# A change to a kernel

A Trainium2 kernel in raw Bass. Each change is traced through the code before it is run; then its result is given, and at the end why.

## The inputs

The reference program's inputs, by name, type and shape:

~~~text
x: float32 [3125, 128]
src: int32 [53125]
dst: int32 [53125]
edge_attr_128: float32 [53125, 128]
edge_type_32: int32 [53125]
edge_weight1: float32 [53125, 1]
L0_gnn_weight: float32 [8, 128, 128]
L0_gnn_w_comp: float32 [32, 8]
L0_gnn_bias_param: float32 [128]
L1_gnn_eps: float32 [1]
L1_gnn_W1: float32 [128, 256]
L1_gnn_b1: float32 [256]
L1_gnn_gamma: float32 [256]
L1_gnn_beta: float32 [256]
L1_gnn_W2: float32 [256, 128]
L1_gnn_b2: float32 [128]
~~~

## The kernel

This version passes the check below. Parts that the changes do not touch are left out, as marked.

~~~python
from contextlib import ExitStack
import concourse.bass as bass
from concourse import mybir
F32 = mybir.dt.float32
F16 = mybir.dt.float16
BF16 = mybir.dt.bfloat16
I32 = mybir.dt.int32
ALU = mybir.AluOpType
ACT = mybir.ActivationFunctionType
AX_X = mybir.AxisListType.X
AX_XY = mybir.AxisListType.XY
ENGINE = mybir.EngineType
P = 128
WIN = 20
FRONT = 12
SHIFT = 5
BACK = WIN - SHIFT
GROUP = 8
UNIT = 2
RING = 4
PAIR = 2
KEYRING = 6
# ... lines 23 to 28 stand in the diff
BN_EPS = 1e-5
def gnn_resnorm_kernel(nc, x, src, dst, edge_attr, etype, norm, weight, w_comp, bias0,
                       eps, w1, b1, gamma, beta, w2, b2, out):
    N, F = x.shape
    E = src.shape[0]
    B = weight.shape[0]
    R = w_comp.shape[0]
    H = w1.shape[1]
    assert F == P and H == 2 * P and R == 32
    T = -(-E // P)
    U = T // UNIT
    GU = GROUP // UNIT
    COUPLES = U // 2
    FRESH = E - (T - 1) * P
    TQ = T // 4
    assert T == 4 * TQ and T % (GROUP * RING) == 0 and 0 < FRESH <= P
    GROUPS = T // GROUP
    NP = N + WIN - 1
    WIDE = 125
    WIDES = -(-N // WIDE)
    assert WIDES * WIDE <= NP and 4 * WIDE <= 512
    CHUNKS = N // CHUNK
    REST = N - CHUNKS * CHUNK
    CT = CHUNK // P
    assert CHUNKS % 2 == 0 and 0 < REST <= P
    QUADS = TQ // 4
    STEPS = QUADS // 2
    EVEN = N // 16 * 16
    MOST = TQ // 16 * 16
    assert TQ == 8 * STEPS and 0 < MOST < TQ - 1 and EVEN < N and 32 * B <= 512
    HIGHS = -(-N // P)
    KEYS = HIGHS * WIN
    FAR = 4096.0
    PAIRS = GROUPS // PAIR
    BLOCKS = PAIRS // BLOCK
    PITCH = HIGHS * BACK + 1
    assert SHIFT <= FRONT <= BACK and PITCH % 2 == 0
    assert PAIR * GROUP * P <= 2048 and KEYS <= 512 and FAR > KEYS and BLOCKS % 2 == 1
    PU = PAIR * GU
    RU = RING * GU
    assert T == U * UNIT and 4 % UNIT == 0
    assert GROUPS == PAIR * PAIRS and PAIRS == BLOCK * BLOCKS and RING == PAIR * BLOCK and BLOCK * SPREAD <= 512
    assert U % 2 == 0 and GU == 4 and 2 * (B + 1) * WIN <= 512
    LOOPED = CHUNKS - 1
# ... lines 73 to 75 left out
    def counted(u):
        return max(0, min(U, 5 * (u + 1) // 4))
    def store_step(p):
        couple = min(w for w in range(COUPLES + 1) if counted(2 * w - 1) >= (p + 1) * PU)
        return couple // 2
    FIRST = [-(-(done_unit(k) + 4) // 2) * 2 for k in range(LOOPED)]
    BACK_AT, ROOT_AT, TURN_AT, KEEP_AT = 6, 11, 15, 16
    STRIDE = done_unit(1) - done_unit(0)
    assert FIRST[-1] + 20 < U and all(done_unit(k) == done_unit(0) + k * STRIDE for k in range(LOOPED))
    NEARS, FARS, COEFS = 2, 2, 5
    RUN_TILES = CT * SPREAD
    FREE_COEF = -(-RUN_TILES // (GROUP * B))
    LEAD = 3
    def split_step(k):
        return (FIRST[k] // 2 + 9) // 2
    def block_step(b):
        return store_step(BLOCK * b + BLOCK - 1) + 2
    def places_for(chunks):
        places = [(i, split_step(chunks - 1)) for i in range(NEARS)]
        places += [(NEARS + i, split_step(2)) for i in range(FARS)]
        if chunks == 1:
            places = [(NEARS + FARS + i, (i + 1) * FREE_COEF - 2) for i in range(COEFS)] + places
        return places
    def plan_runs():
        runs, reached, used = [], [0] * BLOCKS, {}
        for w in range(COUPLES):
            held = any(first - 2 <= 2 * w + 1 <= first + KEEP_AT + 1 for first in FIRST)
            ready = sum(2 * w >= first + KEEP_AT + 2 for first in FIRST)
            best = max((min(2, ready - reached[b]) if w >= 2 * block_step(b) + 5 else 0, -b) for b in range(BLOCKS))
            if held and w % 2:
                continue
            for chunks in range(best[0], 0, -1):
                b = -best[1]
                steps = [(max(opens, -(-used.get(place, 0) // 2), block_step(b)), i, place)
                         for i, (place, opens) in enumerate(places_for(chunks))]
                step, _, place = min(steps)
                if 2 * step + 2 + LEAD <= w:
                    runs.append((w, b, reached[b], reached[b] + chunks, place, step))
                    reached[b] += chunks
                    used[place] = w
                    break
        return runs, reached
    RUNS, REACHED = plan_runs()
    NRUNS = len(RUNS)
    RUN_AT = {run[0]: n for n, run in enumerate(RUNS)}
    LAST_RUNS = [(b, REACHED[b] * CT) for b in range(BLOCKS)]
    FILLS = [(b, first, LOOPED * CT) for b, first in LAST_RUNS if first < LOOPED * CT]
    LOAD_ORDER = [b for b, _, _ in FILLS] + [b for b in range(BLOCKS) if REACHED[b] == LOOPED]
    FINALS = FILLS + [(b, LOOPED * CT, HIGHS) for b in range(BLOCKS)]
    FINAL_BANKS = (7, 3, 4, 6, 5, 1)
    LATE_CHUNKS = ((CHUNKS - 1, CHUNK), (CHUNKS, REST))
    ALL_CHUNKS = tuple((k, CHUNK) for k in range(CHUNKS)) + ((CHUNKS, REST),)
    OUT_BANKS = (4, 5, 6, 7, 2, 3, 0)
    SHARED = (2, 4)
    def run_bank(n):
        return 6 + (RUNS[n][0] + 1) % 2
    def runs_before(w):
# ... lines 133 to 139 stand in the diff
        def sb(name, shape, dt=F32):
            return ctx.enter_context(nc.sbuf_tensor(name, shape, dt))
        def sem(name):
            return ctx.enter_context(nc.semaphore(name))
        attrs = sb("attrs", [P, 2 * GROUP, F])
        weighted_flat = sb("weighted", [P, 2 * GROUP * B * WIN])
        WIDTHS, STARTS, KEY_WIDTHS = (WIN, BACK), (0, SHIFT), (FRONT, BACK)
        HALF = GROUP // 2
        def weighted_tiles(s, i):
            lo = s * HALF * B * sum(WIDTHS) + i * HALF * B * WIDTHS[0]
            return weighted_flat[:, lo:lo + HALF * B * WIDTHS[i]].rearrange("p (t b n) -> p t b n", b=B, n=WIDTHS[i])
        rows_a = attrs[0:TQ, :, :].rearrange("p (i q) f -> p i q f", q=4)
        rows_b = weighted_flat[0:TQ, :].rearrange("p (i q f) -> p i q f", q=4, f=F)
        src_rows, high_rows, dst_rows = rows_a[:, 0].bitcast(I32), rows_a[:, 1].bitcast(I32), rows_a[:, 2].bitcast(I32)
        srcf_rows, dstf_rows, rel_rows, norm_rows, key_rows = rows_a[:, 3], rows_b[:, 0], rows_b[:, 1], rows_b[:, 2], rows_b[:, 3]
        base_col = sb("base_col", [TQ, 2])
        start_col = sb("start_col", [TQ, 4])
        reach_col = sb("reach_col", [TQ, 2, 4])
        beyond = sb("beyond", [TQ, 8])
        ones_col = sb("ones_col", [TQ, 1])
        high_col = sb("high_col", [TQ, 2])
        src_i = sb("src_i", [P, T], I32)
        rel_t = sb("rel_t", [P, T])
        norm_t = sb("norm_t", [P, T])
        key_t = sb("key_t", [P, T])
        base_row = sb("base_row", [1, GROUPS, 2, GU], I32)
        extremes = sb("extremes", [1, 1])
        wide_flag = sb("wide_flag", [1, 1], I32)
        coef = sb("coef", [P, T, B])
        coef_flat = coef[:, :, :].rearrange("p t b -> p (t b)")
        adj_flat = sb("adj_flat", [P, 2 * HIGHS * SPREAD], F16)
        assert 2 * HIGHS * SPREAD >= 20 * P + 2 * T + 32 * TQ
        adj_ring = adj_flat[:, 0:2 * HIGHS * SPREAD].rearrange("p (s n) -> p s n", s=2)
        assert B * WIDE <= B * F
        dst_t = adj_flat[:, 20 * P:20 * P + 2 * T].bitcast(F32)
        quad_hot = adj_flat[:, 0:16 * P].bitcast(BF16).rearrange("p (s e) -> p s e", s=4)
        quad_rows = adj_flat[0:TQ, 20 * P + 2 * T:20 * P + 2 * T + 32 * TQ]
# ... lines 177 to 183 stand in the diff
        etype_hot_flat = sb("etype_hot", [P, 26 * P])
        assert 26 * P >= N and 52 * P >= KEYRING * UNIT * PITCH
        relation_col = sb("relation_col", [P, 1])
        comp_diag = sb("comp_diag", [P, 4, B])
        comp_left = sb("comp_left", [P, 4, B])
        comp_parts = sb("comp_parts", [P, 3, 4 * B], BF16)
        ident = sb("ident", [P, P])
        ident16 = sb("ident16", [P, P], F16)
        iota_key = sb("iota_key", [P, PITCH], F16)
        iota_win = sb("iota_win", [P, WIN])
        iota_wide = sb("iota_wide", [P, WIDE])
        wide_starts = sb("wide_starts", [P, WIDES])
        iota_col = sb("iota_col", [P, 1])
        own_col = sb("own_col", [P, 1])
        zero_col = sb("zero_col", [P, 1])
        ln_eps_col = sb("ln_eps_col", [P, 1])
        bias0_col = sb("bias0_col", [P, 1])
        b1_col = sb("b1_col", [P, 2])
        gamma_col = sb("gamma_col", [P, 2])
        beta_col = sb("beta_col", [P, 2])
        b2_col = sb("b2_col", [P, 1])
        eps_col = sb("eps_col", [P, 1])
        one_eps = sb("one_eps", [P, 1])
        sums_flat = sb("sums_flat", [P, (B + 1) * NP + SPREAD])
        sums = sums_flat[:, 0:(B + 1) * NP].rearrange("p (b n) -> p b n", n=NP)
        key_hot = etype_hot_flat[:, 0:KEYRING * UNIT * PITCH // 2].bitcast(F16).rearrange("p (s t n) -> p s t n", t=UNIT, n=PITCH)
        x1_t = sums[:, B - 1, 0:N]
        gathered_flat = sb("gathered_flat", [P, RING * GROUP * (F + P // 2)])
        gathered = gathered_flat[:, 0:RING * GROUP * F].rearrange("p (t f) -> p t f", f=F)
        LOW_AT = KEYRING * UNIT * PITCH // 2
        assert LOW_AT + KEYRING * UNIT * P // 2 <= 26 * P
        low_hot = etype_hot_flat[:, LOW_AT:LOW_AT + KEYRING * UNIT * P // 2].bitcast(F16) \
            .rearrange("p (s t n) -> p s t n", t=UNIT, n=P)
        LOW = RING * GROUP * F
        W_AT = LOW + T
        SIDE_AT = W_AT + B * F
        OUT_AT = SIDE_AT + SIDES * HIGHS // 2 + 1
        assert OUT_AT + 2 * H <= RING * GROUP * (F + P // 2)
        low_t = gathered_flat[:, LOW:LOW + T]
        w_base = gathered_flat[:, W_AT:W_AT + B * F].rearrange("p (b o) -> p b o", b=B)
        side = gathered_flat[:, SIDE_AT:SIDE_AT + SIDES * HIGHS // 2].bitcast(F16).rearrange("p (s h) -> p s h", h=HIGHS)
        w1_sb = gathered_flat[:, OUT_AT:OUT_AT + H]
        w2_sb = gathered_flat[:, OUT_AT + H:OUT_AT + 2 * H].rearrange("p (j o) -> p j o", j=2)
        src_slots = sb("src_slots", [P, RING * GROUP], I32)
        hot_flat = sb("hot", [P, 2 * GROUP * WIN])
# ... lines 229 to 236 left out
        out_stage = gathered_flat[:, 0:HIGHS * F].rearrange("p (t f) -> p t f", f=F)
        x_stage = gathered_flat[:, HIGHS * F:HIGHS * F + 2 * CHUNK].rearrange("p (s t f) -> p s t f", s=2, f=F)
# ... lines 239 to 247 left out
        def sums_rows(r, first, tiles):
            return sums[:, 3 + 2 * r:5 + 2 * r, first:first + tiles * SPREAD // 2].bitcast(F16)
        def flat_rows(flat, first, tiles):
            return flat[:, first:first + BLOCK * tiles * SPREAD // 2].bitcast(F16).rearrange("p (g n) -> p g n", g=BLOCK)
        LAST_TILES = HIGHS - (LOOPED - 1) * CT
        RUN_WIDTH, LAST_WIDTH = 2 * CT * SPREAD // 2, LAST_TILES * SPREAD // 2
        assert RUN_WIDTH <= 2 * CHUNK and 2 * RUN_WIDTH <= 3 * CHUNK
        assert all(first >= HIGHS - LAST_TILES for _, first in LAST_RUNS) and len(LAST_RUNS) == 13
        assert 2 * RUN_WIDTH + 2 * LAST_WIDTH <= LOOPED * CHUNK and LAST_WIDTH <= 2 * RUN_WIDTH
        assert 4 * LAST_WIDTH <= T * B and COEFS * RUN_TILES <= T * B
        assert 6 * LAST_WIDTH <= RING * GROUP * F and 2 * LAST_WIDTH <= 2 * GROUP * B * WIN
# ... lines 259 to 263 left out
        def last_buffer(b):
            tiles, place = HIGHS - LAST_RUNS[b][1], LOAD_ORDER.index(b)
# ... lines 266 to 288 left out
        def unit_psum(u):
            return psum[:, u // 2 % 3, u % 2 * (B + 1) * WIN:(u % 2 + 1) * (B + 1) * WIN].rearrange("p (b n) -> p b n", n=WIN)
# ... lines 291 to 294 left out
        def adj_counts(u):
            return adj_psum(u).rearrange("p (h n) -> p h n", n=WIN)
        def pair_counts(p):
            return adj_ring[:, p % 2, :].rearrange("p (h n) -> p h n", n=SPREAD)
# ... lines 299 to 339 left out
        adj_zeroed = sem("adj_zeroed")
        counts_copied = sem("counts_copied")
        counts_added = sem("counts_added")
        adj_out = [sem(f"adj_out{i}") for i in range(2)]
# ... lines 344 to 435 left out
        def _(sp):
            for s in range(2):
                sp.sem_inc(x1_out[s], 16)
            def load_rows(rows, ap, signal, spare=None):
# ... lines 440 to 447 left out
                else:
                    sp.dma_start(rows[TQ - 1:TQ, 3, P - FRESH:P],
                                 ap[E - FRESH:E].rearrange("(t e) -> t e", t=1)).then_inc(signal, 16)
                    sp.dma_start(rows[TQ - 1:TQ, 3, 0:P - FRESH].unsqueeze(2), spare).then_inc(signal, 16)
            load_rows(src_rows, src, src_in)
            load_rows(dst_rows, dst, rows_in, dst[E - FRESH:E - FRESH + 1].partition_broadcast(P - FRESH).unsqueeze(0))
# ... lines 454 to 463 left out
            with sp.If(wide < 1):
                def load_attrs(g):
                    if g >= 2:
                        sp.wait_ge(sums_mm, (g - 1) * GU // 2)
                    lo = g % 2 * GROUP
                    own = GROUP - 1 if g + 1 == GROUPS else GROUP
                    sp.dma_start(attrs[:, lo:lo + own, :],
                                 attr_tiles[:, g * GROUP:g * GROUP + own, :]).then_inc(attrs_in[g % 2], 16)
                    if own < GROUP:
                        sp.dma_start(attrs[:, lo + own, :], edge_attr[last_edges, :]).then_inc(attrs_in[g % 2], 16)
                def store_adjacency(p):
                    sp.wait_ge(counts_added, (p + 1) * (PU - 1))
                    sp.dma_start(adjacency[:, p:p + 1, :].rearrange("p g n -> p (g n)"),
                                 adj_ring[:, p % 2, :]).then_inc(adj_out[p % 2], 16)
                def load_rows_of_x(k):
                    if k < LOOPED:
                        sp.wait_ge(bases_mm, k + 1)
                    else:
                        sp.wait_ge(sums_mm, COUPLES - GU // 2)
# ... lines 483 to 487 left out
                def counts_of(b, first, last):
                    return adjacency[:, b * BLOCK:(b + 1) * BLOCK, first * SPREAD:last * SPREAD]
                def stored(b):
                    for i in range(2):
                        sp.wait_ge(adj_out[i], 16 * (b + 1))
# ... lines 493 to 506 left out
                def load_last(b):
                    place = LOAD_ORDER.index(b)
                    stored(b)
                    if place < 4:
                        sp.wait_ge(x1_back, LOOPED)
                        sp.wait_ge(parts_ready, LOOPED)
# ... lines 513 to 517 left out
                    elif place == 12:
                        sp.wait_ge(counts_mm, U)
                    else:
                        sp.wait_ge(sums_mm, COUPLES)
                    sp.dma_start(last_buffer(b), counts_of(b, LAST_RUNS[b][1], HIGHS)).then_inc(last_in[place], 16)
                load_attrs(0)
                load_attrs(1)
                for g in range(GROUPS):
                    for p in range(PAIRS):
# ... lines 527 to 533 left out
                    for k in range(LOOPED):
                        if g == (FIRST[k] + 3) // GU:
# ... lines 536 to 571 left out
            def store_out(k, n):
                if k in SHARED:
                    sp.wait_ge(out_shared, CT * (SHARED.index(k) + 1))
                else:
                    sp.wait_ge(out_ready, sum(len(tiles_of(size)) for c, size in ALL_CHUNKS[:k + 1] if c not in SHARED))
# ... lines 577 to 582 left out
        def _(pool):
# ... lines 584 to 589 left out
            nc.gpsimd.iota(iota_win[:, :], [[1, WIN]], base=0, channel_multiplier=0, **IMPRECISE).then_inc(const_ready, 1)
# ... lines 591 to 599 left out
            nc.gpsimd.memset(zero_col[:, :], 0.0).then_inc(const_ready, 1)
            nc.gpsimd.memset(ln_eps_col[:, :], LN_EPS).then_inc(const_ready, 1)
            def gather_unit(u):
                if u >= RU + 4:
                    pool.wait_ge(added, u - RU - 2)
                for t in range(u * UNIT, (u + 1) * UNIT):
                    if u >= RU:
                        pool.wait_ge(tiles_read, t - RU * UNIT + 1)
                    pool.indirect_dma_start(
                        gathered[:, t % (RING * GROUP), :], None, x[:, :],
# ... lines 610 to 613 left out
                    pool.wait_ge(coef_mm, QUADS * (u + 1 - RU // 2) // (RU // 2))
                gather_unit(u)
            wide = read_flag(pool, ENGINE.Pool)
            with pool.If(wide < 1):
                for u in range(RU, U):
                    gather_unit(u)
            with pool.Else():
                for s in range(RU):
                    pool.wait_ge(gather_in[s], 16 * UNIT)
                for r, table in enumerate((x, x1_table)):
                    if r == 1:
                        pool.wait_ge(x1_out[0], 16 * (CHUNKS // 2 + 2))
                        pool.wait_ge(x1_out[1], 16 * (CHUNKS // 2 + 1))
                    with pool.Fori(0, T) as t:
                        wait_alone(pool, wide_slot[r], t + 1)
                        pool.indirect_dma_start(
                            gathered[:, 0, :], None, table[:, :],
                            bass.IndirectOffsetOnAxis(src_slots[:, 0:1], 0)).then_inc(wide_gather[r], 16)
        @block.scalar
        def _(act):
            act.sem_inc(agg_relu, 2)
            act.sem_inc(x1_t_ready, 2)
            act.sem_inc(hidden_ready, 4)
            act.wait_ge(const_ready, 2)
            nc.scalar.activation(quad_rows.rearrange("p (t r) -> p t r", r=32),
                                 ident[0:TQ, 0:TQ].unsqueeze(2).to_broadcast([TQ, TQ, 32]), ACT.Copy).then_inc(quads_ready, 1)
            act.wait_ge(const_ready, 13)
            cut, total = 4 * NP, (B + 1) * NP + SPREAD
            nc.scalar.activation(sums_flat[:, 0:cut], zero_col[:, 0:1].to_broadcast([P, cut]),
                                 ACT.Copy).then_inc(zeroed, 1)
            act.dma_start(bias0_col[:, :], bias0.rearrange("(p a) -> p a", a=1)).then_inc(weights_in, 16)
            act.dma_start(b2_col[:, :], b2.rearrange("(p a) -> p a", a=1)).then_inc(weights_in, 16)
            for col, vec in ((b1_col, b1), (gamma_col, gamma), (beta_col, beta)):
                for j in range(2):
                    act.dma_start(col[:, j:j + 1],
                                  vec[j * P:(j + 1) * P].rearrange("(p a) -> p a", a=1)).then_inc(weights_in, 16)
            act.dma_start(eps_col[:, :], eps.partition_broadcast(P)).then_inc(weights_in, 16)
            act.dma_start(w_base, weight.rearrange("b i o -> i b o")).then_inc(weights_in, 16)
            act.dma_start(w1_sb, w1[:, :]).then_inc(weights_in, 16)
            act.dma_start(w2_sb, w2.rearrange("(j p) o -> p j o", p=P)).then_inc(weights_in, 16)
            act.wait_ge(low_ready, 1)
            act.wait_ge(turned, 1)
            nc.scalar.activation(key_t[:, :], psum[:, 3, 0:T], ACT.Copy).then_inc(cols_copied, 1)
            nc.scalar.activation(dst_t[:, :], psum[:, 2, 0:T], ACT.Copy).then_inc(cols_copied, 1)
# ... lines 658 to 669 stand in the diff
                    offsets = nc.values_load_multi_w_load_instructions(
                        base_row[0:1, u // GU, 1, :], engines=(ENGINE.Activation,), min_val=0, max_val=SPREAD - WIN,
                        skip_runtime_bounds_check_because="the flag says so")[1]
                    places[:] = offsets
                counts, target = adj_counts(u), pair_counts(p)
                if j == 0:
                    act.wait_ge(adj_zeroed, p + 1)
                else:
                    act.wait_ge(counts_copied, u)
                    if u > SIDES:
                        act.wait_ge(counts_added, (u - SIDES) - (u - SIDES) // PU)
                act.wait_ge(counts_mm, u + 1)
                if j == 0:
                    nc.scalar.activation(target[:, :, 0:WIN], counts, ACT.Copy).then_inc(counts_copied, 1)
                else:
                    nc.scalar.activation(side[:, u % SIDES, :].unsqueeze(2), counts[:, :, 0:1],
                                         ACT.Copy).then_inc(side_ready, 1)
                    nc.scalar.activation(target[:, :, bass.ds(places[u % GU] + 1, WIN - 1)], counts[:, :, 1:WIN],
                                         ACT.Copy).then_inc(counts_copied, 1)
            def keep_agg(k, n):
                act.wait_ge(bases_mm, k + 1)
                nc.scalar.activation(chunk_row(0, k)[:, 0:n], psum[:, chunk_bank(k), 0:n], ACT.Relu,
                                     bias=bias0_col[:, 0:1]).then_inc(agg_kept, 1)
            def chunk_deviations(k, n):
                c, rows = len(tiles_of(n)), min(n, P)
                act.wait_ge(st_var, k * CT + c)
                nc.scalar.activation(ln_std[0:rows, k % 2, 0:c], ln_mv[0:rows, k % 2, 0:c, 1], ACT.Sqrt,
                                     bias=ln_eps_col[0:rows, 0:1]).then_inc(st_std, 1)
            def keep_x1_columns(k, n):
                act.wait_ge(x1_back, k + 1)
                nc.scalar.activation(x1_t[:, k * CHUNK:k * CHUNK + n], psum[:, chunk_bank(k), 0:n],
                                     ACT.Copy).then_inc(x1_kept, 1)
            places = [None] * GU
# ... lines 703 to 719 stand in the diff
                        if u == FIRST[k] + ROOT_AT:
                            chunk_deviations(k, CHUNK)
                        if u == FIRST[k] + KEEP_AT:
                            keep_x1_columns(k, CHUNK)
                for k, n in LATE_CHUNKS:
                    keep_agg(k, n)
                for k, n in LATE_CHUNKS:
                    chunk_deviations(k, n)
                for k, n in LATE_CHUNKS:
                    keep_x1_columns(k, n)
            def wide_slots(r):
                for s in range(RU):
                    act.wait_ge(gather_in[s], 16 * UNIT)
                with act.Fori(0, T) as t:
                    act.wait_ge(wide_tile[r], t + 1)
                    nc.scalar.activation(src_slots[:, 0:1], src_i[:, bass.ds(t, 1)], ACT.Copy).then_inc(wide_slot[r], 1)
            def relu_agg(k, s, n):
                act.wait_ge(agg_mm, k + 1)
                act.wait_ge(agg_turned, k + 1)
                nc.scalar.activation(layer_stage[:, s, 0:n], psum[:, s, 0:n], ACT.Relu,
                                     bias=bias0_col[:, 0:1]).then_inc(agg_relu, 1)
            def deviations(r):
                def stage(k, s, n):
                    c, rows = len(tiles_of(n)), min(n, P)
                    act.wait_ge(ln_var[r], k * CT + c)
                    nc.scalar.activation(ln_std[0:rows, s, 0:c], ln_mv[0:rows, s, 0:c, 1], ACT.Sqrt,
                                         bias=ln_eps_col[0:rows, 0:1]).then_inc(ln_std_ready[r], 1)
                return stage
            def keep_x1(k, s, n):
                act.wait_ge(x1_turned, k + 3)
                nc.scalar.activation(x1_t[:, span(k, n)], psum[:, 4 + s, 0:n], ACT.Copy).then_inc(x1_t_ready, 1)
            with act.If(wide > 0):
                wide_slots(0)
                act.wait_ge(round_done[0], 1)
                act.wait_ge(weights_in, 16 * 12)
                chunk_pipeline(act, relu_agg, deviations(0), keep_x1)
                wide_slots(1)
            act.wait_ge(weights_in, 16 * 12)
            def keep_hidden(k, s, n):
                act.wait_ge(hidden_mm, k + 1)
                for j in range(2):
                    nc.scalar.activation(hidden[:, j, span(k, n)], psum[:, 2 * s + j, 0:n], ACT.Identity,
                                         bias=b1_col[:, j:j + 1]).then_inc(hidden_ready, 1)
            chunk_pipeline(act, keep_hidden)
# ... lines 764 to 786 left out
        def _(pe):
# ... lines 788 to 804 left out
            for place, col in ((0, base_col), (U, high_col)):
                unit_rows = psum[0:1, 4, place:place + U].rearrange("p (t h) -> p h t", h=2)
# ... lines 807 to 819 left out
            nc.tensor.matmul(psum[0:1, 4, 2 * U:2 * U + 8], ones_col[:, :], beyond[:, :],
# ... lines 821 to 843 left out
            def narrow_sums():
# ... lines 845 to 847 left out
                def sums_of_unit(u):
                    g, s, w = u // GU, u // GU % 2, u // 2
                    pe.wait_ge(gather_in[u % RU], (u // RU + 1) * 16 * UNIT)
                    if u % GU == 0:
# ... lines 852 to 856 left out
                    for i in range(UNIT):
                        nc.tensor.matmul(ps[:, 0:B, STARTS[i]:STARTS[i] + WIDTHS[i]],
                                         gathered[:, (u * UNIT + i) % (RING * GROUP), 0:F],
                                         weighted_tiles(s, i)[:, u % GU, :, :],
                                         start=(i == 0), stop=(i == UNIT - 1)).then_inc(tiles_read, 1)
                    for i in range(UNIT):
                        j = (u * UNIT + i) % GROUP
                        last = nc.tensor.matmul(ps[:, B, STARTS[i]:STARTS[i] + WIDTHS[i]], attrs[:, s * GROUP + j, :],
                                                hot_tiles(s, i)[:, u % GU, :],
# ... lines 866 to 868 left out
                def counts_of_unit(u):
# ... lines 870 to 872 left out
                    for i in range(UNIT):
                        source = key_hot[:, u % KEYRING, i, 0:HIGHS * KEY_WIDTHS[i]].rearrange("p (h n) -> p h n", h=HIGHS)
                        for lo, hi in ((0, FRONT), (FRONT, WIN)):
                            if STARTS[i] < hi and lo < STARTS[i] + KEY_WIDTHS[i]:
                                lo = max(lo, STARTS[i])
                                last = nc.tensor.matmul(adj_counts(u)[:, :, lo:hi], low_hot[:, u % KEYRING, i, :],
                                                        source[:, :, lo - STARTS[i]:hi - STARTS[i]],
                                                        start=(i == 0), stop=(i == UNIT - 1 and hi == WIN))
# ... lines 881 to 900 left out
                def block_products(bank, tiles):
                    for h, counts in tiles:
                        k, i = h // CT, h % CT
                        for c in range(3):
                            product = nc.tensor.matmul(psum[:, bank, 0:BLOCK * SPAN],
                                                       x1_part(k, c)[:, i * F:(i + 1) * F],
                                                       counts[:, :, 0:SPAN], start=(h == tiles[0][0] and c == 0),
                                                       stop=(h == tiles[-1][0] and c == 2))
                    product.then_inc(nbr_mm, 1)
                def tiles_in(buffer, at, first, last):
                    counts = buffer.rearrange("p g (h n) -> p g h n", n=SPREAD)
# ... lines 912 to 923 left out
                for u in range(U):
# ... lines 925 to 927 left out
                    for k in range(LOOPED):
# ... lines 929 to 942 left out
                def final_products(n):
# ... lines 944 to 947 left out
                    pe.wait_ge(parts_ready, CHUNKS + 1 if last == HIGHS else LOOPED)
                    if n >= len(FINAL_BANKS):
                        pe.wait_ge(nbr_added, BLOCK * (NRUNS + n + 1 - len(FINAL_BANKS)))
                    elif bank < 6:
                        pe.wait_ge(counts_copied, U)
                    else:
                        pe.wait_ge(nbr_added, BLOCK * (1 + max(m for m in range(NRUNS) if run_bank(m) == bank)))
                        pe.wait_ge(x1_kept, LOOPED)
                    block_products(bank, tiles)
                pe.wait_ge(added, U)
# ... lines 958 to 1049 left out
        def _(dve):
# ... lines 1051 to 1070 left out
            nc.vector.scalar_tensor_tensor(low_t[:, :], key_t[:, :].bitcast(I32), -float(P), src_i[:, :], ALU.mult,
                                           ALU.add).then_inc(low_ready, 1)
# ... lines 1073 to 1078 left out
            for i in range(UNIT):
                last = nc.vector.tensor_scalar(start_col[:, i::UNIT], base_col[:, :], float(STARTS[i]), None, ALU.add)
            link(last)
            nc.vector.tensor_scalar(high_rows, src_rows, P.bit_length() - 1, None, ALU.logical_shift_right)
            link(nc.vector.tensor_tensor(rel_rows, dstf_rows, start_col[:, :].unsqueeze(2).to_broadcast([TQ, 4, P]),
                                         ALU.subtract))
            for i in range(UNIT):
                last = nc.vector.scalar_tensor_tensor(key_rows[:, i::UNIT, :], high_rows[:, i::UNIT, :],
                                                      float(KEY_WIDTHS[i]), rel_rows[:, i::UNIT, :], ALU.mult, ALU.add)
# ... lines 1088 to 1092 left out
            link(nc.vector.tensor_scalar(comp_parts[:, 0, :], comp, 1.0, None, ALU.mult))
            link(nc.vector.tensor_tensor(comp_rest, comp, comp_parts[:, 0, :], ALU.subtract))
            link(nc.vector.tensor_scalar(comp_parts[:, 1, :], comp_rest, 1.0, None, ALU.mult))
# ... lines 1096 to 1098 left out
            nc.vector.tensor_scalar(ones_col[:, :], ident[0:TQ, 0:1], 0.0, 1.0, ALU.mult, ALU.add)
            for i in range(UNIT):
                nc.vector.tensor_scalar(beyond[:, 2 * i:2 * i + 2], reach_col[:, 0, i::UNIT], float(KEY_WIDTHS[i]), None,
# ... lines 1102 to 1109 left out
            def coefficients(c):
                dve.wait_ge(coef_mm, 2 * c + 2)
                nc.vector.tensor_tensor(
                    coef[:, c * 32:(c + 1) * 32, :],
                    psum[:, 7 - c % 2 * 7, 0:32 * B].rearrange("p (t b) -> p t b", b=B),
                    norm_t[:, c * 32:(c + 1) * 32].unsqueeze(2).to_broadcast([P, 32, B]),
                    ALU.mult).then_inc(coef_ready, 1)
            def places_hot(g, s):
                for i, n in enumerate(WIDTHS):
                    last = nc.vector.tensor_tensor(
                        hot_tiles(s % 2, i),
                        rel_t[:, g * GROUP + i:(g + 1) * GROUP:UNIT].unsqueeze(2).to_broadcast([P, HALF, n]),
                        iota_win[:, 0:n].unsqueeze(1).to_broadcast([P, HALF, n]), ALU.is_equal)
                last.then_inc(hot_ready, 1)
            def weight_hot(g, s):
                dve.wait_ge(hot_ready, g + 1)
                for i, n in enumerate(WIDTHS):
                    last = nc.vector.tensor_tensor(
                        weighted_tiles(s % 2, i), hot_tiles(s % 2, i).unsqueeze(2).to_broadcast([P, HALF, B, n]),
                        coef[:, g * GROUP + i:(g + 1) * GROUP:UNIT, :].unsqueeze(3).to_broadcast([P, HALF, B, n]),
                        ALU.mult)
                last.then_inc(select_ready, 1)
            dve.wait_ge(const_ready, 10)
            for k in range(2):
                relation_hot(k)
            dve.wait_ge(norm_turned, 1)
            nc.vector.tensor_copy(norm_t[:, :], psum[:, 0, 0:T]).then_inc(norm_ready, 1)
            dve.wait_ge(norm_ready, 1)
            dve.wait_ge(cols_turned, 1)
            link(nc.vector.tensor_copy(unit_row, psum[0:1, 4, 0:U]))
            unit_bases = unit_row.rearrange("p (g j) -> p g j", j=GU)
            in_pairs = lambda ap: ap.rearrange("p (g h) j -> p g h j", h=PAIR)
            ahead, behind = base_row[:, :, 0, :], base_row[:, :, 1, :]
            in_groups = lambda ap: ap.rearrange("p (g j) -> p g j", j=GU)
            nc.vector.tensor_tensor(in_pairs(behind), in_pairs(unit_bases),
                                    in_pairs(unit_bases)[:, :, 0:1, 0:1].to_broadcast([1, PAIRS, PAIR, GU]),
                                    ALU.subtract)
            nc.vector.tensor_copy(ahead, unit_bases)
            nc.vector.scalar_tensor_tensor(excess[0], unit_row[:, 1:U], float(1 - WIN), unit_row[:, 0:U - 1],
                                           ALU.add, ALU.subtract)
            nc.vector.tensor_tensor(excess[1], psum[0:1, 4, U:2 * U - 1], unit_row[:, 1:U], ALU.subtract)
            link(nc.vector.scalar_tensor_tensor(
                excess[4], iota_win[0:1, 1:LOOPED + 1], float(CHUNK),
                unit_row[:, done_unit(0):done_unit(LOOPED - 1) + 1:STRIDE], ALU.mult, ALU.subtract))
            nc.vector.scalar_tensor_tensor(excess[6], psum[0:1, 4, U + PU - 1:2 * U:PU], float(1 - SPAN),
# ... lines 1155 to 1160 stand in the diff
            nc.vector.tensor_scalar(wide_flag[:, :], extremes[:, 0:1], 0.0, None, ALU.is_gt).then_inc(flag_ready, 1)
            dve.wait_ge(low_ready, 1)
            nc.vector.tensor_copy(rel_t[:, :], psum[:, 1, 0:T]).then_inc(rel_copied, 1)
            def mask_last(*tables):
                dve.wait_ge(rel_copied, 1)
                dve.wait_ge(cols_copied, 2)
                nc.vector.tensor_scalar(own_col[:, :], iota_col[:, :], float(P - FRESH), None, ALU.is_ge).then_inc(masked, 1)
                dve.wait_ge(masked, 1)
                last_cols = [cols[:, T - 1:T] for cols in tables]
                for last_col in last_cols:
                    last = nc.vector.tensor_scalar(last_col, last_col, FAR, own_col[:, 0:1], ALU.add, ALU.mult)
                last.then_inc(masked, 1)
                dve.wait_ge(masked, 2)
                for last_col in last_cols:
                    last = nc.vector.tensor_scalar(last_col, last_col, -FAR, None, ALU.add)
                last.then_inc(masked, 1)
                dve.wait_ge(masked, 3)
            dve.wait_ge(const_ready, 13)
            for k in range(2, QUADS):
                relation_hot(k)
                if k % 2 == 1:
                    coefficients((k - 3) // 2)
            coefficients(STEPS - 1)
            dve.wait_ge(coef_ready, 1)
            for g in range(2):
                places_hot(g, g)
                weight_hot(g, g)
            dve.wait_ge(coef_ready, STEPS)
            dve.wait_ge(zeroed, 2)
            wide = read_flag(dve, ENGINE.DVE)
            def keys_hot(u):
                if u >= KEYRING:
                    dve.wait_ge(counts_mm, u - KEYRING + 1)
                for i in range(UNIT):
                    t = u * UNIT + i
                    nc.vector.tensor_scalar(low_hot[:, u % KEYRING, i, :], iota_key[:, 0:P], low_t[:, t:t + 1],
                                            None, ALU.is_equal)
                    n = HIGHS * KEY_WIDTHS[i]
                    last = nc.vector.tensor_scalar(key_hot[:, u % KEYRING, i, 0:n], iota_key[:, 0:n],
                                                   key_t[:, t:t + 1], None, ALU.is_equal)
                last.then_inc(keys_ready, 1)
            def chunk_residual(k, n):
                c, rows = len(tiles_of(n)), min(n, P)
                node = chunk_row(2, k)[0:rows, 0:c * P]
# ... lines 1205 to 1209 left out
                nc.vector.tensor_tensor(node, psum[0:rows, chunk_bank(k), 0:c * P], chunk_row(1, k)[0:rows, 0:c * P],
                                        ALU.add).then_inc(res_done, 1)
# ... lines 1212 to 1217 left out
            def chunk_norm(k, n):
# ... lines 1219 to 1223 left out
                for i, rows in tiles_of(n):
                    tile = node[0:rows, i * P:(i + 1) * P]
                    nc.vector.tensor_scalar(tile, tile, ln_mv[0:rows, k % 2, i, 0:1], ln_rstd[0:rows, k % 2, i:i + 1],
                                            ALU.subtract, ALU.mult).then_inc(st_norm, 1)
            def chunk_split(k, n, half):
# ... lines 1229 to 1231 left out
                if half == 0:
# ... lines 1233 to 1235 left out
                    nc.vector.tensor_scalar(part[0], x1, 1.0, None, ALU.mult).then_inc(parts_step, 1)
                    dve.wait_ge(parts_step, k * 3 + 1)
                    nc.vector.tensor_tensor(rest, x1, part[0], ALU.subtract).then_inc(parts_step, 1)
                else:
                    dve.wait_ge(parts_step, k * 3 + 2)
                    nc.vector.tensor_scalar(part[1], rest, 1.0, None, ALU.mult).then_inc(parts_step, 1)
# ... lines 1242 to 1245 left out
            def chunk_own(k, n):
                dve.wait_ge(x1_kept, k + 1)
                total = sums[:, B, k * CHUNK:k * CHUNK + n]
                nc.vector.scalar_tensor_tensor(total, x1_t[:, k * CHUNK:k * CHUNK + n], one_eps[:, 0:1], total,
                                               ALU.mult, ALU.add).then_inc(own_added, 1)
            def block_bases(b):
                return nc.values_load_multi_w_load_instructions(
                    base_row[0:1, :, 0, :].rearrange("p (g h) j -> p g h j", h=PAIR)[:, b * BLOCK:(b + 1) * BLOCK, 0, 0],
                    engines=(ENGINE.DVE,), min_val=0,
                    max_val=N - 1, skip_runtime_bounds_check_because="bases are node numbers")[1]
            def add_block(n, bank, firsts):
                dve.wait_ge(nbr_mm, n + 1)
                for j in range(BLOCK):
                    window = sums_flat[:, bass.ds(firsts[j] + B * NP, SPAN)]
                    if BLOCK * n + j:
                        dve.wait_ge(nbr_added, BLOCK * n + j)
                    nc.vector.tensor_tensor(window, psum[:, bank, j * SPAN:(j + 1) * SPAN], window,
                                            ALU.add).then_inc(nbr_added, 1)
            def narrow_sums():
# ... lines 1265 to 1267 left out
                def shared_column(u, share):
                    p = u // PU
                    dve.wait_ge(counts_copied, u + 1)
                    dve.wait_ge(side_ready, u - u // PU)
                    if u % PU > 1:
                        dve.wait_ge(counts_added, u - 1 - u // PU)
                    shared = pair_counts(p)[:, :, bass.ds(share, 1)]
                    nc.vector.tensor_tensor(shared, side[:, u % SIDES, :].unsqueeze(2), shared, ALU.add).then_inc(counts_added, 1)
# ... lines 1276 to 1280 left out
                for w in range(COUPLES):
                    g = 2 * w // GU
# ... lines 1283 to 1285 left out
                    for c in ripe:
                        if c // GU not in shares:
                            shares = {h: shares[h] for h in shares if h + 1 == c // GU}
                            shares[c // GU] = group_values(c // GU, 1, SPREAD - WIN)
# ... lines 1290 to 1294 left out
                    for k in range(LOOPED):
                        if w == FIRST[k] // 2 + 10:
                            dve.wait_ge(own_added, k + 1)
                    for j in range(2):
                        u = 2 * w + j
                        window = sums[:, :, bass.ds(places[u % GU], WIN)]
                        if u:
                            dve.wait_ge(added, u)
                        nc.vector.tensor_tensor(window, unit_psum(u), window, ALU.add).then_inc(added, 1)
                    for c in range(min(U, counted(2 * w - 2) + KEYRING), min(U, counted(2 * w) + KEYRING)):
# ... lines 1305 to 1309 left out
                    for c in ripe:
                        if c % PU:
                            shared_column(c, shares[c // GU][c % GU])
                    for k in range(LOOPED):
# ... lines 1314 to 1331 left out
                dve.wait_ge(added, U)
# ... lines 1333 to 1340 left out
                for n, (b, first, last) in enumerate(FINALS):
                    if n == len(FILLS):
                        dve.wait_ge(nbr_added, BLOCK * (NRUNS + n))
                        for k, size in LATE_CHUNKS:
                            chunk_own(k, size)
# ... lines 1346 to 1350 left out
            def bias_x1():
                nc.vector.tensor_scalar(x1_t[:, :], x1_t[:, :], b2_col[:, 0:1], None, ALU.add).then_inc(x1_biased, 1)
            def wide_round(r):
                adds = 2 if r == 0 else 1
                with dve.Fori(0, T) as t:
                    with dve.Fori(0, WIDES) as w:
                        j = t * WIDES + w
                        dve.wait_ge(wide_add[r], j * adds + 1)
                        nc.vector.tensor_scalar(wide_hot_sb[:, :], iota_wide[:, :], wide_starts[:, bass.ds(w, 1)],
                                                dst_t[:, bass.ds(t, 1)], ALU.add, ALU.is_equal).then_inc(wide_hot[r], 1)
                        if r == 0:
                            dve.wait_ge(wide_hot[r], j + 1)
                            nc.vector.tensor_tensor(
                                wide_weighted[:, :, :], wide_hot_sb[:, :].unsqueeze(1).to_broadcast([P, B, WIDE]),
                                coef[:, bass.ds(t, 1), :].rearrange("p t b -> p (t b)").unsqueeze(2)
                                .to_broadcast([P, B, WIDE]), ALU.mult).then_inc(wide_select, 1)
                        dve.wait_ge(wide_mm[r], j + 1)
                        if r == 0:
                            window = sums[:, 0:B, bass.ds(w * WIDE, WIDE)].rearrange("p (h b) n -> p h b n", b=4)
                            nc.vector.tensor_tensor(
                                window, psum[:, 0:B // 4, 0:4 * WIDE].rearrange("p h (b n) -> p h b n", b=4),
                                window, ALU.add).then_inc(wide_add[r], 1)
                        window = sums[:, B, bass.ds(w * WIDE, WIDE)]
                        nc.vector.tensor_tensor(window, wide_psum(B), window, ALU.add).then_inc(wide_add[r], 1)
# ... lines 1375 to 1383 left out
            def normalise(r, k, s, n, source, target, signal):
# ... lines 1385 to 1388 left out
                for i, rows in tiles_of(n):
                    nc.vector.tensor_scalar(target(i, rows), source(i, rows), ln_mv[0:rows, s, i, 0:1],
                                            ln_rstd[0:rows, s, i:i + 1], ALU.subtract, ALU.mult).then_inc(signal, 1)
            def first_residual(k, s, n):
# ... lines 1393 to 1397 left out
                nc.vector.tensor_tensor(node_stage[0:rows, s, 0:c, :],
                                        psum[0:rows, 2 + s, 0:c * P].rearrange("p (t f) -> p t f", f=F),
                                        x_stage[0:rows, s, 0:c, :], ALU.add).then_inc(res_ready[0], 1)
# ... lines 1401 to 1405 left out
            def add_own(k, s, n):
                dve.wait_ge(x1_t_ready, k + 3)
                total = sums[:, B, span(k, n)]
                nc.vector.scalar_tensor_tensor(total, x1_t[:, span(k, n)], one_eps[:, 0:1], total,
                                               ALU.mult, ALU.add).then_inc(own_added, 1)
            dve.wait_ge(weights_in, 16 * 12)
            link(nc.vector.tensor_scalar(one_eps[:, :], eps_col[:, :], 1.0, None, ALU.add))
# ... lines 1413 to 1434 left out
            link(nc.vector.tensor_tensor(bn_scale[:, :], bn_rstd[:, :], gamma_col[:, :], ALU.mult))
            link(nc.vector.tensor_tensor(bn_ms[:, :], bn_mv[:, :, 0], bn_scale[:, :], ALU.mult))
# ... lines 1437 to 1446 left out
            def second_norm(k, n):
# ... lines 1448 to 1453 left out
                if k in SHARED:
                    nc.vector.scalar_tensor_tensor(ln_shift[:, k % 2, :], ln_mv[:, k % 2, :, 0], -1.0, ln_rstd[:, k % 2, :],
                                                   ALU.mult, ALU.mult).then_inc(shift_ready, 1)
                    return
                for i, rows in tiles_of(n):
                    nc.vector.tensor_scalar(out_stage[0:rows, k * CT + i, :], out_tile(k, i, rows),
                                            ln_mv[0:rows, k % 2, i, 0:1], ln_rstd[0:rows, k % 2, i:i + 1],
                                            ALU.subtract, ALU.mult).then_inc(out_ready, 1)
# ... lines 1462 to 1486 left out
~~~

## The check

Each version is built for the chip and then run in the instruction-level simulator with its race detector on. The run must end, and the outputs must be finite and agree with the reference within bounds. A version can fail by a data race, a semaphore race, a deadlock, NaN or inf, wrong values, a read of memory that it has not written, or a refusal by the build. The simulator fills memory that was never written with NaN and refuses most reads of bytes that still belong to an earlier tile.

## Change 1, to the kernel above

~~~diff
--- before.py
+++ after.py
@@ -23,6 +23,7 @@
 SLOTS = 4
 SPREAD = 144
 SPAN = 132
+FILLED = 96
 BLOCK = 2
 CHUNK = 512
 LN_EPS = 1e-5
@@ -133,7 +134,7 @@
         return sum(run[0] < w for run in RUNS)
     def run_uses(n):
         return [m for m in range(n) if RUNS[m][4] == RUNS[n][4]]
-    assert HIGHS * SPREAD % GROUP == 0
+    assert FRONT + WIN <= FILLED < SPAN <= SPREAD
     adjacency = nc.dram_tensor("adjacency", (P, PAIRS, HIGHS * SPREAD), F16, kind="Internal").ap()
     x1_table = nc.dram_tensor("x1_table", (N, F), F32, kind="Internal").ap()
     with ExitStack() as ctx:
@@ -177,7 +178,7 @@
         etype16_rows = adj_flat[0:TQ, 16 * P:20 * P].rearrange("p (q e) -> p q e", q=4)
         etype_rows = coef_flat[0:TQ, 0:4 * P].bitcast(I32).rearrange("p (q e) -> p q e", q=4)
         unit_row = coef_flat[0:1, 8 * P:8 * P + U]
-        ranges = (U - 1, U - 1, U, U, LOOPED, 8, PAIRS)
+        ranges = (U - 1, U - 1, U, U, LOOPED, 8, PAIRS, PAIRS)
         excess = [coef_flat[0:1, 10 * P + sum(ranges[:i]):10 * P + sum(ranges[:i + 1])] for i in range(len(ranges))]
         excess_row = coef_flat[0:1, 10 * P:10 * P + sum(ranges)]
         assert U <= 2 * P and 10 * P + sum(ranges) <= T * B
@@ -658,12 +659,13 @@
             nc.scalar.activation(sums_flat[:, cut:total], zero_col[:, 0:1].to_broadcast([P, total - cut]),
                                  ACT.Copy).then_inc(zeroed, 1)
             wide = read_flag(act, ENGINE.Activation)
-            def zero_adjacency(s, j):
-                size = HIGHS * SPREAD // GROUP
-                piece = nc.scalar.activation(adj_ring[:, s, j * size:(j + 1) * size],
-                                             zero_col[:, 0:1].to_broadcast([P, size]), ACT.Copy)
-                if j == GROUP - 1:
-                    piece.then_inc(adj_zeroed, 1)
+            def zero_tail(p):
+                if p >= 2:
+                    act.wait_ge(adj_out[p % 2], 16 * (p // 2))
+                end = SPREAD if p < 2 else SPAN
+                nc.scalar.activation(pair_counts(p)[:, :, FILLED:end],
+                                     zero_col[:, 0:1].unsqueeze(2).to_broadcast([P, HIGHS, end - FILLED]),
+                                     ACT.Copy).then_inc(adj_zeroed, 1)
             def copy_counts(u):
                 p, j = u // PU, u % PU
                 if u % GU == 0:
@@ -703,17 +705,12 @@
             with act.If(wide < 1):
                 act.wait_ge(coef_ready, STEPS)
                 act.wait_ge(cols_copied, 2)
-                for j in range(GROUP):
-                    zero_adjacency(0, j)
+                zero_tail(0)
                 for u in range(U):
                     for c in range(counted(u - 1), counted(u)):
-                        p, j = c // PU, c % PU
                         copy_counts(c)
-                        if p + 1 < PAIRS and j >= PU // 2:
-                            if j == PU // 2 and p >= 1:
-                                act.wait_ge(adj_out[(p + 1) % 2], 16 * ((p + 1) // 2))
-                            for i in range(2):
-                                zero_adjacency((p + 1) % 2, 2 * j - PU + i)
+                        if c % PU == PU - 1 and c // PU + 1 < PAIRS:
+                            zero_tail(c // PU + 1)
                     for k in range(LOOPED):
                         if u == FIRST[k] + 4:
                             keep_agg(k, CHUNK)
@@ -1155,6 +1152,8 @@
                                            unit_row[:, 0:U:PU], ALU.add, ALU.subtract)
             nc.vector.tensor_scalar(in_groups(excess[2]), behind, float(WIN - SPREAD), None, ALU.add)
             nc.vector.tensor_scalar(in_groups(excess[3]), behind, -1.0, None, ALU.mult)
+            nc.vector.tensor_scalar(excess[7], in_pairs(behind)[:, :, PAIR - 1, GU - 1], -1.0, float(FILLED - WIN),
+                                    ALU.mult, ALU.add)
             dve.wait_ge(turned, 1)
             link(nc.vector.tensor_copy(excess[5], psum[0:1, 4, 2 * U:2 * U + 8]))
             link(nc.vector.tensor_reduce(extremes[:, 0:1], excess_row, AX_X, ALU.max))
~~~

### Trace

1. The hunks in order.
- Hunk 1 adds `FILLED = 96`.
- Hunk 2 swaps the divisibility assert for `FRONT + WIN <= FILLED < SPAN <= SPREAD`.
- Hunk 3 adds an eighth range of `PAIRS` columns to `excess` and `excess_row` in `coef_flat`.
- Hunk 4 replaces `zero_adjacency` (whole slot of `adj_ring`, eight pieces) with `zero_tail(p)` on ScalarE: columns `FILLED:end` of each h, waiting on `adj_out`, incrementing `adj_zeroed`.
- Hunk 5 calls `zero_tail(0)` before the loop and `zero_tail(p+1)` after the last unit of pair p; the old `adj_out` wait leaves the loop.
- Hunk 6 adds a VectorE write of `excess[7]`, which feeds `extremes` and `wide_flag`.

2. Constants. GU = 4, PU = 8, RU = 16. The new assert reads 32 <= 96 < 132 <= 144, which holds. `len(LAST_RUNS) == 13` gives BLOCKS = 13, PAIRS = 26, GROUPS = 52, U = 208, T = 416. The ranges sum to 207+207+208+208+LOOPED+8+26+26 = 890+LOOPED. The assert needs 1280+890+LOOPED <= 416·B. With the passing sum, 2144+LOOPED <= 416·B already forces B >= 6, so the limit is at least 2496 and the 26 extra columns fit.

3. `excess[7]`. `behind` is [1, GROUPS, GU] int32; `in_pairs(behind)[:, :, 1, 3]` is [1, 26], the offset of the last unit from the first unit of its pair. The value is 76 − offset, written as fp32 into SBUF. If a last unit starts before column 76, the flag goes wide and the ring is not used. Is `behind` ready? It is written by the `tensor_tensor` five VectorE instructions earlier, with `link(...)` on `excess[4]` between; the body of `link` is left out, and its use reads as a wait on its own instruction. The new write is followed by `link(tensor_copy(excess[5]...))` before the `tensor_reduce`, the same distance that protects `excess[3]`. With that link as a completion wait on an in-order queue, the read is ordered.

4. Are columns 0:96 written in every pair without zeroing? Unit j = 0 writes `target[:, :, 0:WIN]`. Unit j > 0 writes `places+1 .. places+19`. `excess[0]` bounds next − previous <= 19, so the next unit's first written column places'+1 <= places+20, adjacent to the previous window's end places+19. No gap opens. The last unit has places >= 76, so its window reaches at least column 95. Columns 0..95 are covered. `shared_column` reads column places' <= places+19, inside the previous window. Coverage closes.

5. Columns 96:144. For p = 0, 1 they are zeroed to 144. For p >= 2 only 96:132 are zeroed; 132:144 keep zero or older counts, which are written bytes, so `store_adjacency` reads nothing unwritten. `block_products` reads `counts[:, :, 0:SPAN]` only, so stale values above 132 do not enter the sums. The operand is an fp32 broadcast from `zero_col` into a strided fp16 [P, HIGHS, 36 or 48] SBUF view, at element-aligned offsets; ScalarE may write that.

6. `adj_zeroed`. One increment per pair, as before; `copy_counts` with j == 0 waits `adj_zeroed >= p + 1`: 1 for p = 0, 14 for p = 13, 26 for p = 25. `zero_tail` runs for p = 0..25, so each value is reached. That wait orders the tail write before later windows that reach past column 96.

7. The `adj_out` wait. Old: before zeroing slot (p+1)%2, wait 16·((p+1)//2). New: `zero_tail(q)` with q = p+1 waits `adj_out[q % 2] >= 16 * (q // 2)`. q = 2 waits 16 on slot 0 (store of pair 0); q = 13 waits 96 on slot 1 (pairs 1,3,…,11, six stores); q = 25 waits 192. The values are the same, and the wait now sits later in the ScalarE stream, after unit 7 rather than unit 4, so it cannot add a cycle. The j == 0 write of pair q follows this wait on the same queue, so it cannot overwrite the slot during the store. For q >= 2 the chain is complete: earlier writes → `counts_added` → store → `adj_out`.

8. First use of each slot. `adj_ring` aliases the setup data in `adj_flat`, in fp16 elements: `quad_hot` 0:2048, `etype16_rows` 2048:2560, `dst_t` 2560:3392, `quad_rows` 3392:6720 (TQ = 104). `KEYS <= 512` gives HIGHS <= 25, and `6720 <= 2·HIGHS·144` gives HIGHS >= 24. A slot is 3456 or 3600 elements. So `dst_t` lies wholly in slot 0, and slot 1 overlaps only `quad_rows`.

9. Who wrote those bytes, and is the overwrite ordered? `dst_t` is written by ScalarE with `cols_copied`; `act.wait_ge(cols_copied, 2)` stays before `zero_tail(0)`. Readers of `quad_hot` are covered by `act.wait_ge(coef_ready, STEPS)`. `quad_rows` is written by ScalarE with `quads_ready`, and its consumers lead to `coef_mm` and `coef_ready` through lines left out. Previously the zeroing came first over all bytes; now the windows of units 0..7 are the first writes to columns 0:96, but they issue after the same two waits on the ScalarE queue. The waits cover them equally.

10. Does VectorE touch `dst_t` in the narrow path? `mask_last(*tables)` writes `cols[:, T-1:T]`; its calls are left out, so which tables it receives in the narrow branch is not seen. Column T−1 of `dst_t` is at elements 3390:3392, h = 23, columns 78:80. The old zeroing hit those bytes with no wait on `masked`, so a narrow call on `dst_t` is excluded by the passing result, and outside `mask_last`, `dst_t` is read only in `wide_round`.

11. Neighbours of `zero_tail(p+1)` on ScalarE. It follows `copy_counts` of unit 8p+7, which writes slot p%2; the tail writes the other slot, so they are disjoint. For q = 1 no earlier ring access exists. `shared_column` of pair p works on slot p%2 while the tail writes slot (p+1)%2. Overlapping windows within a pair are ordered by `counts_copied >= u`, unchanged. Is a shared add of unit u overwritten by a later window? That needs places''+1 <= places, and it did not depend on zeroing.

12. Store of pair p. It waits `counts_added >= 7(p+1)`; each add waits `counts_copied >= u + 1`, and those copies follow the `adj_zeroed` wait. So the tail write of pair p precedes the store read.

13. Data. If some pair, such as the last with the partial tile, ends before offset 76, `wide_flag` selects the wide path, which is slower but independent of the ring. Whether the inputs trigger it is not visible. With SPAN = 132 sized for a pair, an average span near N/26 ≈ 120 nodes puts the last unit near 7/8 of that, about 105, above 76.

14. Weighing. No fault is found that is certain or possible on the printed lines. The riskiest new access is the store reading columns 0:96 that are no longer zeroed; it is closed by `excess[0]` together with the new `excess[7]` line, which force contiguous coverage up to column 95. The residual risk is the wide path being taken or an unseen line. The forecast is a pass.

Verdict before the run: it passes the check (chance of passing: 80 in 100).

### Result

The version passed the check. It also gave the right result on a Trainium2 chip.

## Why change 1 passed

A near version read memory that it had not written, or went out of bounds:

~~~text
RuntimeError: Attempt to read data for sbuf tensor adj_flat (id: 22) accessed memory that's partially uninitialized
~~~

From that version to this one:

~~~diff
--- before.py
+++ after.py
@@ -663,6 +663,7 @@
                 if p >= 2:
                     act.wait_ge(adj_out[p % 2], 16 * (p // 2))
-                nc.scalar.activation(pair_counts(p)[:, :, FILLED:SPAN],
-                                     zero_col[:, 0:1].unsqueeze(2).to_broadcast([P, HIGHS, SPAN - FILLED]),
+                end = SPREAD if p < 2 else SPAN
+                nc.scalar.activation(pair_counts(p)[:, :, FILLED:end],
+                                     zero_col[:, 0:1].unsqueeze(2).to_broadcast([P, HIGHS, end - FILLED]),
                                      ACT.Copy).then_inc(adj_zeroed, 1)
             def copy_counts(u):
~~~

The risk lies in `store_adjacency`, which DMAs the whole slot `adj_ring[:, p % 2, :]`, all 144 columns of each h, while `block_products` uses only `0:SPAN`. Every byte the store reads must have been written first; this rule comes from the check and the near version's message.

Columns 0:96 are covered by adjoining windows (`excess[0]`, `excess[7]`). Columns 132:144 are written for certain only by `end = SPREAD if p < 2 else SPAN`, on the first use of each slot.

The near version zeroed `FILLED:SPAN` alone. A slot holds 3600 elements (the bounds of step 8 leave HIGHS 24 or 25, and `PITCH % 2 == 0` rules out 24), so slot 1 ends at 7200. The printed setup aliases end with `quad_rows` at 6720. Columns 132:144 of the last h of slot 1 (7188:7200) therefore have no earlier writer unless a window reaches them. `etype16_rows` and `quad_rows` lie on partitions 0:TQ alone, so in slot 0 the same columns of h = 14 (2148:2160) have no printed earlier writer on partitions 104 to 127 either. The message names only `adj_flat`; the reader is likely the store of pair 0 or of pair 1, the first use of each slot.

In the kernel before the change, `zero_adjacency` wrote the whole slot. In the new version, columns 132:144 hold earlier bytes for p >= 2, and the `adj_out` wait orders the rewrite of columns 96:132.

No chip run of the near version is shown; the unwritten columns lie outside `0:SPAN`, so its outputs there would likely be unaffected.

The trace in hindsight. Step 5 decided it: zeroing to 144 for p = 0, 1 leaves the store nothing unwritten, with step 4 closing 0:96.

Step 3 is false in "five VectorE instructions earlier": the write of `behind` is at least eight back, with `ahead` and `excess[0]`, `[1]`, `[4]`, `[6]`, `[2]`, `[3]` between.

Step 3 guessed the body of `link`; steps 9 and 10 rested on left-out lines, step 10 also on the passing result; step 13 estimated node spans. Step 14 named columns 0:96 as the riskiest read of the store; the lines that separate the near version from this one put the fault in columns 132:144.

The pass settles the ordering doubts of steps 3, 9 and 10 for the path taken. It does not print `wide_flag`; the near version's failure on `adj_flat` makes the narrow path likely.

To carry over. When the zeroing of a staging buffer is narrowed to the columns the compute uses, check the DMA that copies the buffer out: every byte it reads, padding columns included, needs a writer on the first use of each slot.
